# A change to a kernel

A Trainium2 kernel in raw Bass. Each change is traced through the code before it is run; then its result is given, and at the end why.

## The inputs

From the reference program:

~~~python
kernel_name = 'mk_conv_attn_hybrid_d2_conv_nchw512_r4_aa1917'
~~~

The reference program's inputs, by name, type and shape:

~~~text
x: float32 [4, 128, 16, 16]
L0_conv_wf: float32 [32, 128]
L0_conv_bf: float32 [32]
L0_conv_gf: float32 [32]
L0_conv_betaf: float32 [32]
L0_conv_mf: float32 [32]
L0_conv_vf: float32 [32]
L0_conv_wg: float32 [32, 128]
L0_conv_bg: float32 [32]
L0_conv_gg: float32 [32]
L0_conv_betag: float32 [32]
L0_conv_mg: float32 [32]
L0_conv_vg: float32 [32]
L0_conv_wh: float32 [32, 128]
L0_conv_bh: float32 [32]
L0_conv_wv: float32 [128, 32]
L0_conv_bv: float32 [128]
L1_attn_Wk: float32 [128, 128]
L1_attn_bk: float32 [128]
L1_attn_Wq: float32 [128, 128]
L1_attn_bq: float32 [128]
L1_attn_Wv: float32 [128, 128]
L1_attn_bv: float32 [128]
L1_ffn_Wg: float32 [128, 8]
L1_ffn_W1: float32 [8, 128, 512]
L1_ffn_W2: float32 [8, 512, 128]
~~~

## The kernel

This version passes the check below. Parts that the changes do not touch are left out, as marked.

~~~python
import concourse.bass as bass
from concourse import mybir
from contextlib import ExitStack
def conv_attention_moe_kernel(
    nc: bass.Bass,
    x: bass.AP,
    wf: bass.AP, bf: bass.AP, gf: bass.AP, betaf: bass.AP, mf: bass.AP, vf: bass.AP,
    wg: bass.AP, bg: bass.AP, gg: bass.AP, betag: bass.AP, mg: bass.AP, vg: bass.AP,
    wh: bass.AP, bh: bass.AP, wv: bass.AP, bv: bass.AP,
    Wk: bass.AP, bk: bass.AP, Wq: bass.AP, bq: bass.AP, Wv: bass.AP, bvalue: bass.AP,
    Wgate: bass.AP, W1: bass.AP, W2: bass.AP,
    out: bass.AP,
):
    fp32 = mybir.dt.float32
    fp16 = mybir.dt.float16
# ... lines 16 to 23 left out
    P = 128
    A = N // P
    T = B * A
    MID = wf.shape[0]
# ... lines 28 to 37 left out
    XS = 16.0
    WS = 256.0
    x_v = x.rearrange("b c h w -> c b (h w)")
    out_v = out.rearrange("b c h w -> c b (h w)")
    NB = (2 * HN + E * (P - 1)) // P
    NBR = 8
    assert NB - E < NBR
    S = NB * P
    ROW = P + 4
    LOADS = 5
    assert NB % LOADS == 0
    BIG = 1.5 * 2.0 ** 30
    XR, GR, YR = 3, 4, 2
    UNITS = E * FC
    FOUR = 16
    rows_dram = nc.dram_tensor("rows_dram", [S, ROW], fp32).ap()
    def row(v, n=1):
        return v.rearrange("(a n) -> a n", a=n)
    def half(h):
# ... lines 57 to 62 stand in the diff
        tokens:0 convsT:0 bnT:0 convs:0 convs:1 convs:2 foldT:0 convs:3 scores:0 fold:0
        scores:1 tokens:1 probsT:0 branch:0 scores:2 probsT:1 scores:3 mix:0 mix:1 probsT:2
        branch:1 probsT:3 normT:0 mix:2 normT:1 mix:3 keys:0 values:0 keys:1 logits:0
        normT:2 values:1 logits:1 normT:3 keys:2 values:2 read:0 logits:2 keys:3 read:1
        values:3 logits:3 finalT:0 read:2 finalT:1 read:3 route:0 unit:0 unit:1 unit:2
        finalT:2 unit:3 unit:4 unit:5 unit:6 unit:7 unit:8 finalT:3 unit:9 unit:10
        unit:11 route_half:0 unit:12 unit:13 unit:14 unit:15 places:0 unit:16 unit:17 residual:0
        unit:18 unit:19 unit:20 unit:21 unit:22 unit:23 unit:24 unit:25 unit:26 unit:27 unit:28
        unit:29 unit:30 unit:31 turn:0 turn:1"""
    SCALAR_ORDER = """
        tokens_high:0 tokens_high:1 relus:0 relus:1 relus:2 tokens_copy:0 relus:3 exp0:0
        tokens_copy:1 attention_high:0 exp0:1 probsT_copy:0 branch_copy:0 probsT_copy:1
        exp0:2 exp0:3 probsT_copy:2 branch_copy:1 value_bias_high:0 probsT_copy:3
        norm_high:0 weights:0 norm_high:1 keys_copy:0 keys_copy:1 norm_high:2 exp1:0
        norm_high:3 keys_copy:2 exp1:1 weights:1 keys_copy:3 exp1:2 weights:2 exp1:3
        final_copy:0 final_copy:1 unit:0 unit:1 tanh:0 unit:2 weights:3 turned_copy:2 unit:3
        unit:4 unit:5 weights:4 unit:6 unit:7 weights:5 unit:8 turned_copy:3
        weights:6 unit:9 rows_high:2 unit:10 unit:11 rows_high:3 unit:12 unit:13 tanh_half:0
# ... lines 81 to 110 left out
    with ctx:
        def sb(name, shape, dt=fp32):
            return ctx.enter_context(nc.sbuf_tensor(name, shape, dt))
        def sb_in(place, name, shape, dt=fp32):
            return place.enter_context(nc.sbuf_tensor(name, shape, dt))
        def sem(name):
            return ctx.enter_context(nc.semaphore(name))
        bn_rows = sb("bn_rows", [10, MID])
        bn_cols = sb("bn_cols", [3 * MID, 10])
        bias_rows = sb("bias_rows", [2, P])
        bh_row = sb("bh_row", [1, MID])
        bias_cols = sb("bias_cols", [P, 3])
        wf_s = sb("wf_s", [MID, P])
        wg_s = sb("wg_s", [MID, P])
        wh_s = sb("wh_s", [MID, P])
        wv_s = sb("wv_s", [P, MID])
        MK = 3 * MID
        wfgT = sb("wfgT", [P, 2, 3, MID])
        wfgTh = sb("wfgTh", [P, 2, MK], fp16)
# ... lines 130 to 142 stand in the diff
        identb = sb("identb", [P, P], bf16)
        maskb = sb("maskb", [P, P], bf16)
        warm_b = sb("warm_b", [P, 512], bf16)
        ones = sb("ones", [1, P])
        iota_e = sb("iota_e", [P, E])
        power = sb("power", [P, 2])
        qscale = sb("qscale", [P, 2])
        bn_var = sb("bn_var", [MK, 2])
        bn_inv = sb("bn_inv", [MK, 2])
        bn_gain = sb("bn_gain", [MK, 2])
        bn_scale = sb("bn_scale", [MK, 2])
        bn_off = sb("bn_off", [MK, 2])
        bn_move = sb("bn_move", [MK, 2])
        bn_beta = sb("bn_beta", [MK, 2])
        bn_bias = sb("bn_bias", [MK, 2])
        bn_scale_w = sb("bn_scale_w", [MK, 2])
        hv = sb("hv", [P, T, P])
        xb = sb("xb", [P, T, P])
# ... lines 161 to 170 left out
        yTh = sb("yTh", [P, B, N], fp16)
        yTl = sb("yTl", [P, B, N], fp16)
        aw = sb("aw", [P, 3 * P + E])
        awh = sb("awh", [P, 3 * P + E], fp16)
        awl = sb("awl", [P, 3 * P + E], fp16)
# ... lines 176 to 190 left out
        zh = sb("zh", [P, HBT, N], fp16)
        zl = sb("zl", [P, HBT, N], fp16)
# ... lines 193 to 207 left out
        chosen = sb("chosen", [P, HT, E], fp16)
        whole = sb("whole", [P, E])
        before = sb("before", [P, E + 1, E])
# ... lines 211 to 225 left out
        earlier = sb("earlier", [P, P], fp16)
        all_ones = sb("all_ones", [P, P], fp16)
        identh = sb("identh", [P, P], fp16)
        token_row = sb("token_row", [P, HN], fp16)
# ... lines 230 to 235 left out
        row_z = rows[:, :, 0:P].bitcast(fp16)
# ... lines 237 to 239 left out
        W1h = sb("W1h", [P, E, F], fp16)
        W1l = sb("W1l", [P, E, F], fp16)
        W2hl = sb("W2hl", [P, E, FC, 2, P], fp16)
        hidh = sb("hidh", [P, HB, HN], fp16)
        hidl = sb("hidl", [P, HB, HN], fp16)
        with ExitStack() as attention:
            xT = sb_in(attention, "xT", [P, B, N])
            xh = sb_in(attention, "xh", [P, B, N], fp16)
            xl = sb_in(attention, "xl", [P, B, N], fp16)
            fg = sb_in(attention, "fg", [MK, 2, 2, N])
            fg3 = sb_in(attention, "fg3", [MK, B, 2, N], fp16)
            prob0 = sb_in(attention, "prob0", [P, T, N])
            prob0T = sb_in(attention, "prob0T", [P, T, N])
        with ExitStack() as experts:
            xg = sb_in(experts, "xg", [P, NB, ROW])
            zg = sb_in(experts, "zg", [P, XR, 2 * P], fp16)
            spread = sb_in(experts, "spread", [P, GR, HN], fp16)
            outh = sb_in(experts, "outh", [P, YR, P], fp16)
            rest = sb_in(experts, "rest", [P, YR, P])
            outl = sb_in(experts, "outl", [P, YR, P], fp16)
            total = sb_in(experts, "total", [P, B, N])
            hid = sb_in(experts, "hid", [P, HB, HN])
        slot_z = xg[:, :, 0:P].bitcast(fp16)
        slot_meta = xg[:, :, P:ROW]
        bank = [ctx.enter_context(nc.psum_tensor(f"bank{i}", [P, 512], fp32)) for i in range(8)]
        pS = pPT = pU = pYT = pKQ = pL = pR = pZ = bank[0:4]
        pV = [bank[4], bank[5], bank[4], bank[5]]
# ... lines 267 to 270 left out
        pWF, pBN, pWV, pFOLD = bank[2], bank[3], bank[4], bank[6]
# ... lines 272 to 278 left out
        PLACES = slice(HT * E, (2 * HT + 1) * E)
# ... lines 280 to 285 left out
        bias_row_in = sem("bias_row_in")
        attnw_in = sem("attnw_in")
        w_in = [sem(f"w_in{e}") for e in range(E)]
        zero_set = sem("zero_set")
        warm_set = sem("warm_set")
        ident_set = sem("ident_set")
        mask_set = sem("mask_set")
        ones_set = sem("ones_set")
# ... lines 294 to 316 left out
        fold_bias_ready = sem("fold_bias_ready")
# ... lines 318 to 323 left out
        nmax0_ready = sem("nmax0_ready")
        prob0_ready = sem("prob0_ready")
        rec0_ready = sem("rec0_ready")
        pT_done = sem("pT_done")
        prob0T_ready = sem("prob0T_ready")
        u_done = sem("u_done")
        t0_ready = sem("t0_ready")
        st0_ready = sem("st0_ready")
        mv0_ready = sem("mv0_ready")
        ve0_ready = sem("ve0_ready")
        rstd0_ready = sem("rstd0_ready")
        y_ready = sem("y_ready")
        ty_ready = sem("ty_ready")
        yT_done = sem("yT_done")
        yTh_ready = sem("yTh_ready")
        yTl_ready = sem("yTl_ready")
        kq_done = sem("kq_done")
        kq_ready = sem("kq_ready")
# ... lines 342 to 348 stand in the diff
        rec1_ready = sem("rec1_ready")
        vals_ready = sem("vals_ready")
        r_done = sem("r_done")
        t1_ready = sem("t1_ready")
        st1_ready = sem("st1_ready")
        mv1_ready = sem("mv1_ready")
        ve1_ready = sem("ve1_ready")
        rstd1_ready = sem("rstd1_ready")
        z_ready = sem("z_ready")
        zT_done = sem("zT_done")
        zh_ready = sem("zh_ready")
        zl_ready = sem("zl_ready")
        rt_done = sem("rt_done")
        rl_ready = sem("rl_ready")
        top_ready = sem("top_ready")
        topi_ready = sem("topi_ready")
        topf_ready = sem("topf_ready")
        gap_ready = sem("gap_ready")
# ... lines 367 to 427 left out
                    h, e = h - 1, E - 1
                else:
                    e = e - 1
            return h, e, c
        def low_block(n):
            return (low_pool, len(POOL_LOW) + n // 2 + 1) if n % 2 else (low_dve, UNITS - len(POOL_LOW) + n // 2 + 1)
        BN_IN = 16 * 7
        BN_G_IN = 16 * 3
        BIAS_IN = 16 * 3
        ATTNW_IN = 16 * 4
        @block.sync
        def _(sync):
            sync.dma_start(xT[:, half(0), :], x_v[:, half(0), :]).then_inc(x_in[0], 16)
            sync.dma_start(wf_s[:, :], wf).then_inc(wfg_in, 16)
            for k, v in enumerate((bf, gf, betaf, mf, vf, bg, gg)):
                sync.dma_start(bn_rows[k:k + 1, :], row(v)).then_inc(bn_in, 16)
            sync.dma_start(xT[:, half(1), :], x_v[:, half(1), :]).then_inc(x_in[1], 16)
            sync.dma_start(wv_s[:, :], wv).then_inc(wvh_in, 16)
# ... lines 446 to 452 stand in the diff
                sync.dma_start(aw[:, k * P:k * P + w.shape[1]], w).then_inc(attnw_in, 16)
            for e in range(E):
                sync.dma_start(W1f[:, e, :], W1[e, :, :]).then_inc(w_in[e], 16)
                sync.dma_start(W2f[:, e, :].rearrange("p (c d) -> p c d", c=FC),
                               W2[e, :, :].rearrange("(c p) d -> p c d", p=P)).then_inc(w_in[e], 16)
            sync.wait_ge(zero_row_set, 1)
            sync.dma_start(rows_dram.rearrange("(n p) c -> p n c", p=P),
                           zero_row[:, :].unsqueeze(1).broadcast_to([P, NB, ROW])).then_inc(zeros_out, 16)
            sync.wait_ge(scattered, 16 * 2 * HT)
            per = NB // LOADS
            for q in range(LOADS):
                r = slice(q * per, (q + 1) * per)
                sync.dma_start(xg[:, r, :],
                               rows_dram.rearrange("(n p) c -> p n c", p=P)[:, r, :]).then_inc(xg_in[q], 16)
            sync.wait_ge(total_ready, 1)
            sync.dma_start(out_v[:, half(0), :], total[:, half(0), :]).then_inc(out_stored, 16)
            for k in range(HBT):
                sync.wait_ge(total_ready, k + 2)
                sync.dma_start(out_v[:, HBT + k, :], total[:, HBT + k, :]).then_inc(out_stored, 16)
            sync.wait_ge(out_stored, 16 * (1 + HBT))
        @block.gpsimd
        def _(pool):
            pool.memset(warm_b[:, :], 0.0).then_inc(warm_set, 1)
            pool.memset(ident[:, :], 0.0).then_inc(zero_set, 1)
            pool.wait_ge(zero_set, 1)
            pool.affine_select(out=ident[:, :], in_=ident[:, :], compare_op=ALU.not_equal, fill=1.0,
                               base=0, pattern=[[-1, P]], channel_multiplier=1).then_inc(ident_set, 1)
            for k, v in enumerate((betag, mg, vg)):
                pool.dma_start(bn_rows[7 + k:8 + k, :], row(v)).then_inc(bn_g_in, 16)
            pool.memset(power[:, :], -0.5).then_inc(consts_set, 1)
# ... lines 483 to 493 stand in the diff
                               base=0, pattern=[[1, P]], channel_multiplier=-1).then_inc(mask_set, 1)
# ... lines 495 to 500 stand in the diff
                pool.memset(before[:, :, :], 1.0).then_inc(zero_set, 1)
                pool.memset(identh[:, :], 0.0).then_inc(zero_set, 1)
                pool.iota(token_row[:, :], pattern=[[1, HN]], base=1, channel_multiplier=0,
                          allow_small_or_imprecise_dtypes=True).then_inc(slots_set, 1)
                pool.iota(lane_at[:, :], pattern=[[P, E]], base=0, channel_multiplier=0,
                          allow_small_or_imprecise_dtypes=True).then_inc(slots_set, 1)
                pool.iota(block_at[:, :], pattern=[[P, NBR]], base=0, channel_multiplier=0,
                          allow_small_or_imprecise_dtypes=True).then_inc(slots_set, 1)
                pool.iota(slot_id[:, :], pattern=[[P, NB]], base=0, channel_multiplier=1,
# ... lines 510 to 516 stand in the diff
                                   base=-1, pattern=[[1, P]], channel_multiplier=-1).then_inc(slots_set, 1)
                pool.affine_select(out=before[:, :, :], in_=before[:, :, :], compare_op=ALU.is_ge, fill=0.0,
                                   base=-1, pattern=[[1, E + 1], [-1, E]], channel_multiplier=0).then_inc(slots_set, 1)
            def bn_pow(_):
                par = bn_cols[:, :].rearrange("p (w k) -> p w k", k=5)
                pool.wait_ge(bn_cols_ready, 1)
                pool.wait_ge(consts_set, 3)
                pool.tensor_scalar(bn_var[:, :], par[:, :, 4], BN_EPS, None, ALU.add).then_inc(bn_var_ready, 1)
                pool.wait_ge(bn_var_ready, 1)
                pool.tensor_tensor(bn_inv[:, :], bn_var[:, :], power[0:MK, :], ALU.pow).then_inc(bn_inv_ready, 1)
            def rstd(b, mv, ve, rs, mv_ready, ve_ready, rs_ready):
                r = slice(A * b, A * b + A)
                pool.wait_ge(mv_ready, b + 1)
                pool.tensor_scalar(ve[:, r], mv[:, r, 1], LN_EPS, None, ALU.add).then_inc(ve_ready, 1)
                pool.wait_ge(ve_ready, b + 1)
                pool.tensor_tensor(rs[:, r], ve[:, r], power[:, 0:A], ALU.pow).then_inc(rs_ready, 1)
            def rstd_0(b):
                rstd(b, mv0, ve0, rstd0, mv0_ready, ve0_ready, rstd0_ready)
            def residual(b):
                r = slice(A * b, A * b + A)
# ... lines 537 to 568 left out
            def branches_low(b):
                pool.wait_ge(fgh_ready, b + 1)
                for w, r in ((0, 2), (1, 1)):
                    q = slice(r * MID, (r + 1) * MID)
# ... lines 573 to 576 left out
            def weights_scale(e):
                pool.wait_ge(w_in[e], 32)
                for w in (W1f, W2f):
                    pool.tensor_scalar(w[:, e, :], w[:, e, :], WS, None, ALU.mult).then_inc(ws_ready, 1)
# ... lines 581 to 587 left out
                        pool.tensor_tensor(W2hl[:, e, :, 1, :], w[:, e, :].rearrange("p (c d) -> p c d", c=FC),
                                           W2hl[:, e, :, 0, :], ALU.subtract).then_inc(wl_pool, 1)
            steps = {"weights_scale": weights_scale, "first_weights_low": first_weights_low,
                     "branches_low": branches_low, "bn_pow": bn_pow, "rstd0": rstd_0,
                     "residual": residual, "rstd1": rstd_1, "slot_constants": slot_constants, "scatter": scatter,
                     "unit": lambda n: unit(0, n // FC, n % FC, n // FC % 2)}
            for step, k in in_order(GPSIMD_ORDER):
                steps[step](k)
            for n in range(NB):
                block_low(n)
        @block.scalar
        def _(act):
            act.dma_start(wg_s[:, :], wg).then_inc(wfg_in, 16)
            def tokens_high(h):
                act.wait_ge(x_in[h], 16)
                act.activation(xh[:, half(h), :], xT[:, half(h), :], ACT.Copy).then_inc(xh_ready, 1)
            def attention_high(_):
                act.wait_ge(attnw_in, ATTNW_IN)
# ... lines 606 to 612 stand in the diff
                act.wait_ge(xT_done, h + 1)
                act.activation(xb[:, r, :].rearrange("p t n -> p (t n)"), pX[h][:, :],
                               ACT.Copy).then_inc(xb_ready, 1)
            def branch_copy(h):
                r = slice(h * HT, (h + 1) * HT)
                act.wait_ge(hv_done, h + 1)
                act.activation(hv[:, r, :].rearrange("p t n -> p (t n)"), pHV[h][:, :], ACT.Copy,
                               scale=1.0 / WS).then_inc(hv_ready, 1)
            def relus(b):
                act.wait_ge(fg_done, b + 1)
                act.wait_ge(bn_ready, 1)
                if b >= 2:
                    act.wait_ge(fg3_ready, b - 1)
                for w in range(2):
                    last = act.activation(fg[:, b % 2, w, :], pFG[b][0:MK, w * N:(w + 1) * N], ACT.Relu,
                                          bias=bn_bias[0:MK, w:w + 1], scale=bn_scale_w[0:MK, w:w + 1])
                last.then_inc(fg_ready, 1)
            def exp_0(b):
# ... lines 631 to 635 left out
            def probsT_copy(b):
                act.wait_ge(pT_done, b + 1)
                act.activation(prob0T[:, A * b:A * b + A, :].rearrange("p a n -> p (a n)"),
                               pPT[b][:, :], ACT.Copy).then_inc(prob0T_ready, 1)
            def norm_high(b):
                act.wait_ge(yT_done, b + 1)
                act.activation(yTh[:, b, :], pYT[b][:, 0:N], ACT.Copy, scale=XS).then_inc(yTh_ready, 1)
            def keys_copy(b):
                act.wait_ge(kq_done, b + 1)
                act.activation(kT[:, b, :], pKQ[b][:, 0:N], ACT.Identity,
                               scale=1.0 / (XS * WS), bias=bias_cols[:, 0:1]).then_inc(kq_ready, 1)
                act.activation(qT[:, b, :], pKQ[b][:, N:2 * N], ACT.Identity,
                               scale=1.0 / (XS * WS), bias=bias_cols[:, 1:2]).then_inc(kq_ready, 1)
# ... lines 649 to 655 left out
            def final_copy(b):
                act.wait_ge(zT_done, b + 1)
                act.activation(zh[:, b, :], pZ[b][:, 0:N], ACT.Copy, scale=XS).then_inc(zh_ready, 1)
            def turned_copy(b):
                act.wait_ge(zT_done, b + 1)
                act.activation(zT[:, b - HBT, :], pZ[b][:, 0:N], ACT.Copy).then_inc(zT_ready, 1)
            def rows_high(b):
                r = slice(A * (b - HBT), A * (b - HBT) + A)
                act.wait_ge(z_ready, b + 1)
                act.activation(row_z[:, r, 0:P], z[:, A * b:A * b + A, :], ACT.Copy,
                               scale=XS).then_inc(rows_high_ready, 1)
            def tanhs(h, scale=0.5 / (XS * WS)):
# ... lines 668 to 672 left out
            def block(n):
# ... lines 674 to 676 left out
                act.activation(hidh[:, n % HB, :], pUP[n % 2][:, :], ACT.Silu,
                               scale=1.0 / (XS * WS)).then_inc(high_ready, 1)
                act.activation(hid[:, n % HB, :], pUP[n % 2][:, :], ACT.Silu,
                               scale=1.0 / (XS * WS)).then_inc(hid_ready, 1)
                if n >= 2:
                    out_high(n - 2)
                if n == 4:
                    act.wait_ge(accT_done, 1)
                    act.activation(total[:, half(0), :].rearrange("p b n -> p (b n)"), pOUT[:, :],
                                   ACT.Copy).then_inc(total_ready, 1)
            def out_high(n):
# ... lines 688 to 691 left out
                act.activation(outh[:, n % YR, :], pDN[n % 2][:, 0:P], ACT.Copy,
                               scale=slot_gate[:, n:n + 1]).then_inc(outh_ready, 1)
            def total_copy():
                act.wait_ge(sum_done, NB)
                for k in range(HBT):
                    act.activation(total[:, HBT + k, :], pSUM[:, k * N:(k + 1) * N], ACT.Copy).then_inc(total_ready, 1)
            def weights(e):
                for k, (whi, w) in enumerate(((W1h[:, e, :], W1f[:, e, :]),
# ... lines 700 to 704 left out
                    act.activation(whi, w, ACT.Copy,
                                   scale=1.0 if e < POOL_WEIGHTS else WS).then_inc(wh_ready, 1)
            def unit(h, e, c, parity):
# ... lines 708 to 711 left out
                act.activation(hidh[:, c, :], up_bank(n)[:, :], ACT.Silu,
                               scale=1.0 / (XS * WS)).then_inc(high_ready, 1)
                full = hid[:, c, :] if n < FOUR else up_bank(n)[:, :]
                act.activation(full, up_bank(n)[:, :], ACT.Silu, scale=1.0 / (XS * WS)).then_inc(hid_ready, 1)
# ... lines 716 to 730 left out
        def _(dve):
            def convs_copy(_):
                dve.wait_ge(wfT_done, 1)
                src = pWF[:, 0:2 * MID].rearrange("p (w m) -> p w m", w=2)
                for r in range(3):
                    last = dve.tensor_scalar(wfgT[:, :, r, :], src, WS, None, ALU.mult)
# ... lines 737 to 744 left out
            def bn_copy(_):
                dve.wait_ge(bnT_done, 1)
                dve.tensor_copy(bn_cols[:, :], pBN[0:3 * MID, 0:10]).then_inc(bn_cols_ready, 1)
                dve.wait_ge(consts_set, 3)
                dve.wait_ge(bn_cols_ready, 1)
                par = bn_cols[:, :].rearrange("p (w k) -> p w k", k=5)
                dve.tensor_tensor(bn_gain[:, :], par[:, :, 1], qscale[0:MK, :], ALU.mult).then_inc(bn_step, 1)
                dve.tensor_tensor(bn_off[:, :], par[:, :, 0], par[:, :, 3], ALU.subtract).then_inc(bn_step, 1)
                dve.tensor_tensor(bn_beta[:, :], par[:, :, 2], qscale[0:MK, :], ALU.mult).then_inc(bn_step, 1)
            def bn_fold(_):
                dve.wait_ge(bn_inv_ready, 1)
                dve.wait_ge(bn_step, 3)
                dve.tensor_tensor(bn_scale[:, :], bn_inv[:, :], bn_gain[:, :], ALU.mult).then_inc(bn_step, 1)
                dve.wait_ge(bn_step, 4)
                dve.tensor_tensor(bn_move[:, :], bn_off[:, :], bn_scale[:, :], ALU.mult).then_inc(bn_step, 1)
                dve.wait_ge(bn_step, 5)
                dve.tensor_scalar(bn_scale_w[:, :], bn_scale[:, :], 1.0 / WS, None, ALU.mult).then_inc(bn_step, 1)
                dve.wait_ge(bn_step, 6)
                dve.tensor_tensor(bn_bias[:, :], bn_move[:, :], bn_beta[:, :], ALU.add).then_inc(bn_ready, 1)
            def tokens_split(h):
                dve.wait_ge(xh_ready, h + 1)
                dve.tensor_tensor(xl[:, half(h), :], xT[:, half(h), :], xh[:, half(h), :],
# ... lines 767 to 774 stand in the diff
                dve.scalar_tensor_tensor(out=awl[:, :], in0=aw[:, :], scalar=WS, in1=awh[:, :],
                                         op0=ALU.mult, op1=ALU.subtract).then_inc(awl_ready, 1)
            def branches_high(b):
                dve.wait_ge(fg_ready, b + 1)
                dve.tensor_copy(fg3[:, b, :, :].rearrange("p w n -> p (w n)"),
                                fg[:, b % 2, :, :].rearrange("p w n -> p (w n)")).then_inc(fgh_ready, 1)
            def fold_prepare(_):
                dve.wait_ge(wvT_done, 1)
                dve.tensor_copy(bias_cols[:, 0:2], pWV[:, P:P + 2]).then_inc(wvT_ready, 1)
                dve.tensor_copy(bias_cols[0:MID, 2:3], pWV[0:MID, P + 2:P + 3]).then_inc(wvT_ready, 1)
                dve.tensor_copy(wvT[:, :], pWV[0:MID, 0:P]).then_inc(wvT_ready, 1)
# ... lines 786 to 798 stand in the diff
                dve.tensor_reduce(nmax0[:, A * b:A * b + A], pS[b][:, :].rearrange("p (a n) -> p a n", a=A),
                                  AX.X, ALU.max, negate=True).then_inc(nmax0_ready, 1)
            def stats(b, src, st, src_ready, count, st_ready):
                dve.wait_ge(src_ready, count)
                for i in range(A * b, A * b + A):
                    last = dve.bn_stats(st[:, i, :], src[:, i, :])
                last.then_inc(st_ready, 1)
            def aggregate(b, st, mv, st_ready, mv_ready):
                dve.wait_ge(st_ready, b + 1)
                for i in range(A * b, A * b + A):
                    last = dve.bn_aggr(mv[:, i, :], st[:, i, :])
                last.then_inc(mv_ready, 1)
            def normalize(b, src, mv, rs, dst, mv_ready, rs_ready, dst_ready):
                dve.wait_ge(mv_ready, b + 1)
                dve.wait_ge(rs_ready, b + 1)
                for i in range(A * b, A * b + A):
                    last = dve.tensor_scalar(dst[:, i, :], src[:, i, :], mv[:, i, 0:1], rs[:, i:i + 1],
                                             ALU.subtract, ALU.mult)
# ... lines 817 to 820 left out
            def add_0(b):
# ... lines 822 to 824 left out
                for a in range(A):
                    i = A * b + a
                    dve.scalar_tensor_tensor(out=t0[:, i, :], in0=pU[b][:, a * P:(a + 1) * P],
                                             scalar=rec0[:, i:i + 1], in1=xb[:, i, :],
                                             op0=ALU.mult, op1=ALU.add).then_inc(t0_ready, 1)
# ... lines 830 to 835 left out
            def normT_copy(b):
                dve.wait_ge(yTh_ready, b + 1)
                dve.scalar_tensor_tensor(out=yTl[:, b, :], in0=pYT[b][:, 0:N], scalar=XS, in1=yTh[:, b, :],
                                         op0=ALU.mult, op1=ALU.subtract).then_inc(yTl_ready, 1)
# ... lines 840 to 849 left out
            def scale_values(b):
                dve.wait_ge(rec1_ready, b + 1)
                dve.wait_ge(v_done, b + 1)
                for a in range(A):
                    i = A * b + a
                    last = dve.tensor_scalar(vals[:, i, :], pV[b][:, a * P:(a + 1) * P], rec1[:, i:i + 1],
                                             float(P) ** -0.5 / (XS * WS), ALU.mult, ALU.mult)
# ... lines 857 to 870 left out
            def tokens_low(b):
                dve.wait_ge(zh_ready, b + 1)
                dve.scalar_tensor_tensor(out=zl[:, b, :], in0=pZ[b][:, 0:N], scalar=XS, in1=zh[:, b, :],
                                         op0=ALU.mult, op1=ALU.subtract).then_inc(zl_ready, 1)
# ... lines 875 to 877 left out
            def top_two(_):
                r = slice(0, HT)
# ... lines 880 to 886 left out
            def one_hots(_):
# ... lines 888 to 891 left out
                lane = iota_e[:, :].unsqueeze(1).broadcast_to([P, HT, E])
                dve.tensor_tensor(oh1[:, :, :], topf[:, :, 0:1].broadcast_to([P, HT, E]), lane,
                                  ALU.is_equal).then_inc(oh_ready, 1)
                dve.tensor_tensor(oh2[:, :, :], topf[:, :, 1:2].broadcast_to([P, HT, E]), lane,
                                  ALU.is_equal).then_inc(oh_ready, 1)
            def gate_tokens(_):
                r = slice(0, HT)
                dve.wait_ge(tanh_ready, 1)
                dve.tensor_scalar(g1[:, :, :], tanh[:, r, :], -0.5 / WS, 0.5 / WS, ALU.mult, ALU.add).then_inc(g_ready, 1)
                dve.tensor_scalar(g2[:, :, :], tanh[:, r, :], 0.5 / WS, 0.5 / WS, ALU.mult, ALU.add).then_inc(g_ready, 1)
                dve.wait_ge(g_ready, 2)
                dve.wait_ge(oh_ready, 2)
                dve.tensor_tensor(gw1[:, :, :], oh1[:, :, :], g1[:, :, :].broadcast_to([P, HT, E]),
                                  ALU.mult).then_inc(gw_ready, 1)
                dve.tensor_tensor(gw2[:, :, :], oh2[:, :, :], g2[:, :, :].broadcast_to([P, HT, E]),
                                  ALU.mult).then_inc(gw_ready, 1)
                dve.wait_ge(gw_ready, 2)
                dve.tensor_tensor(gate[:, :, :], gw1[:, :, :], gw2[:, :, :], ALU.add).then_inc(gate_ready, 1)
            def rows_low(b):
                r = slice(A * (b - HBT), A * (b - HBT) + A)
                dve.wait_ge(rows_high_ready, b - HBT + 1)
                dve.scalar_tensor_tensor(out=row_z[:, r, P:2 * P], in0=z[:, A * b:A * b + A, :], scalar=XS,
                                         in1=row_z[:, r, 0:P], op0=ALU.mult,
                                         op1=ALU.subtract).then_inc(rows_low_ready, 1)
            def top_two_half(_):
                r = slice(HT, 2 * HT)
# ... lines 918 to 925 left out
            def chosen_experts(_):
                dve.wait_ge(topi_ready, 2 * HT)
                index = topi[:, HT:2 * HT, 0:2].rearrange("p t k -> p k t").unsqueeze(3).broadcast_to([P, 2, HT, E])
                lane = iota_e[:, :].unsqueeze(1).unsqueeze(1).broadcast_to([P, 2, HT, E])
# ... lines 930 to 932 left out
            def gate_slots(_):
                dve.wait_ge(tanh_ready, 2)
                dve.tensor_scalar(row_meta[:, :, 1], tanh[:, HT:2 * HT, 0], -0.5 / WS, 0.5 / WS, ALU.mult,
                                  ALU.add).then_inc(meta_ready, 1)
                dve.tensor_scalar(row_meta[:, :, 2], tanh[:, HT:2 * HT, 0], 1.0 / WS, None,
                                  ALU.mult).then_inc(meta_ready, 1)
            def first_slots(_):
# ... lines 940 to 944 left out
                dve.tensor_tensor(near[:, :, :], ranks, lane_at[:, :].unsqueeze(1).broadcast_to([P, HT, E]),
# ... lines 946 to 949 left out
                dve.tensor_tensor(fill[:, :, :], rounded[:, :].unsqueeze(1).broadcast_to([P, E + 1, E]),
                                  before[:, :, :], ALU.mult).then_inc(slot_step, 1)
# ... lines 952 to 956 left out
            def slots(_):
                ranks = pRT[1][:, HT * E:2 * HT * E].rearrange("p (t e) -> p t e", t=HT)
                dve.wait_ge(slot_step, 5)
                dve.scalar_tensor_tensor(out=moved[:, :, :], in0=ranks, scalar=float(P),
                                         in1=beyond[:, :].unsqueeze(1).broadcast_to([P, HT, E]),
                                         op0=ALU.is_ge, op1=ALU.mult).then_inc(slot_step, 1)
# ... lines 963 to 965 left out
                dve.tensor_tensor(place_of[:, :, :, :], oh[:, :, :, :],
                                  place[:, :, :].unsqueeze(1).broadcast_to([P, 2, HT, E]),
                                  ALU.mult).then_inc(slot_step, 1)
# ... lines 969 to 973 left out
            def blocks(_):
                dve.wait_ge(first_ready, 1)
                dve.tensor_tensor(passed[:, :, :], block_at[:, :].unsqueeze(2).broadcast_to([1, NBR, E - 1]),
                                  first[0:1, 1:E].unsqueeze(1).broadcast_to([1, NBR, E - 1]),
# ... lines 978 to 981 left out
            def slot_gates(_):
# ... lines 983 to 987 left out
                dve.tensor_tensor(more[:, :], second[:, :], slot_meta[:, :, 2], ALU.mult).then_inc(slot_step, 1)
# ... lines 989 to 1002 left out
            def out_low(n):
# ... lines 1004 to 1007 left out
                dve.scalar_tensor_tensor(out=rest[:, n % YR, :], in0=pDN[n % 2][:, 0:P], scalar=g,
                                         in1=outh[:, n % YR, :], op0=ALU.mult,
                                         op1=ALU.subtract).then_inc(rest_ready, 1)
                dve.wait_ge(rest_ready, n + 1)
                dve.scalar_tensor_tensor(out=outl[:, n % YR, :], in0=pDN[n % 2][:, P:2 * P], scalar=g,
                                         in1=rest[:, n % YR, :], op0=ALU.mult,
# ... lines 1014 to 1028 left out
            def weights_low(e):
                for k, (wl, w, whi) in enumerate(((W1l, W1f, W1h), (None, W2f, None))):
                    dve.wait_ge(wh_ready, 2 * e + k + 1)
                    if k == 0:
                        dve.scalar_tensor_tensor(out=wl[:, e, :], in0=w[:, e, :], scalar=WS, in1=whi[:, e, :],
                                                 op0=ALU.mult, op1=ALU.subtract).then_inc(wl_ready, 1)
                    else:
                        dve.scalar_tensor_tensor(out=W2hl[:, e, :, 1, :],
                                                 in0=w[:, e, :].rearrange("p (c d) -> p c d", c=FC), scalar=WS,
                                                 in1=W2hl[:, e, :, 0, :], op0=ALU.mult,
                                                 op1=ALU.subtract).then_inc(wl_ready, 1)
            def gate_output(e):
# ... lines 1041 to 1044 left out
                for i in range(HT):
                    dve.scalar_tensor_tensor(out=acc[:, i, :], in0=pDN[e % 2][:, i * P:(i + 1) * P],
                                             scalar=gate[:, i, e:e + 1], in1=(acc if e else t1)[:, i, :],
                                             op0=ALU.mult, op1=ALU.add).then_inc(acc_added, 1)
# ... lines 1049 to 1081 left out
        def _(pe):
# ... lines 1083 to 1086 left out
            def convsT(_):
                pe.wait_ge(ident_set, 1)
                pe.wait_ge(wfg_in, 32)
                pe.transpose(pWF[:, 0:MID], wf_s[:, :], ident[0:MID, 0:MID])
                pe.transpose(pWF[:, MID:2 * MID], wg_s[:, :], ident[0:MID, 0:MID]).then_inc(wfT_done, 1)
# ... lines 1092 to 1103 left out
                last.then_inc(fg_done, 1)
            def bnT(_):
                pe.wait_ge(ident_set, 1)
                pe.wait_ge(bn_in, BN_IN)
                pe.wait_ge(bn_g_in, BN_G_IN)
                for r in range(3):
                    last = pe.matmul(pBN[r * MID:(r + 1) * MID, 0:10], bn_rows[:, :], ident[0:10, 0:10],
                                     start=True, stop=True)
                last.then_inc(bnT_done, 1)
            def foldT(_):
                pe.wait_ge(ident_set, 1)
                pe.wait_ge(wvh_in, 32)
                pe.wait_ge(bias_in, BIAS_IN)
                pe.transpose(pWV[:, P:P + 2], bias_rows[0:2, :], ident[0:2, 0:2])
                pe.transpose(pWV[0:MID, P + 2:P + 3], bh_row[:, :], ident[0:1, 0:1])
                pe.transpose(pWV[0:MID, 0:P], wv_s[:, :], ident[:, :]).then_inc(wvT_done, 1)
            def fold_convs(_):
                pe.wait_ge(wvT_ready, 3)
# ... lines 1122 to 1129 stand in the diff
                pe.wait_ge(x_in[h], 16)
                if h == 1:
                    pe.wait_ge(wvT_ready, 3)
                for i in range(HT):
                    b, a = h * HBT + i // A, i % A
                    last = pe.transpose(pX[h][:, i * P:(i + 1) * P], xT[:, b, a * P:(a + 1) * P], ident[:, :])
                last.then_inc(xT_done, 1)
            def branch(h):
                if h == 1:
# ... lines 1139 to 1152 stand in the diff
                for a in range(A):
                    last = pe.matmul(pS[b][:, a * N:(a + 1) * N], fg3[:, b, 0, a * P:(a + 1) * P],
                                     fg3[:, b, 1, :], start=True, stop=True)
                last.then_inc(s_done, 1)
            def probsT(b):
                pe.wait_ge(prob0_ready, A * (b + 1))
                for j in range(A):
                    for a in range(A):
                        col = j * N + a * P
                        last = pe.transpose(pPT[b][:, col:col + P],
                                            prob0[:, A * b + a, j * P:(j + 1) * P], ident[:, :])
                last.then_inc(pT_done, 1)
            def mix(b):
                pe.wait_ge(prob0T_ready, b + 1)
                pe.wait_ge(hv_ready, b // HBT + 1)
                for a in range(A):
                    for j in range(A):
                        last = pe.matmul(pU[b][:, a * P:(a + 1) * P],
                                         prob0T[:, A * b + j, a * P:(a + 1) * P], hv[:, A * b + j, :],
                                         start=(j == 0), stop=(j == A - 1))
                last.then_inc(u_done, 1)
            def normT(b):
                pe.wait_ge(y_ready, b + 1)
                for a in range(A):
                    last = pe.transpose(pYT[b][:, a * P:(a + 1) * P], y[:, A * b + a, :], ident[:, :])
                last.then_inc(yT_done, 1)
            def keys(b):
                pe.wait_ge(awl_ready, 1)
                pe.wait_ge(yTl_ready, b + 1)
                split_product(pKQ[b][:, 0:N], awh[:, 0:P], awl[:, 0:P], yTh[:, b, :], yTl[:, b, :])
                split_product(pKQ[b][:, N:2 * N], awh[:, P:2 * P], awl[:, P:2 * P],
                              yTh[:, b, :], yTl[:, b, :]).then_inc(kq_done, 1)
# ... lines 1185 to 1197 stand in the diff
                pe.wait_ge(ident_set, 2)
                pe.wait_ge(kq_ready, 2 * (b + 1))
                for a in range(A):
                    lo, hi = (0, N) if a == 0 else (N, LW)
                    pe.matmul(pL[b][:, lo:hi], kT[:, b, a * P:(a + 1) * P], qT[:, b, a * P:N],
                              start=True, stop=False)
                    last = pe.matmul(pL[b][:, lo:lo + P], identb[:, :], maskb[:, :],
                                     start=False, stop=True)
                last.then_inc(l_done, 1)
            def read(b):
                pe.wait_ge(prob1_ready, A * (b + 1))
                pe.wait_ge(vals_ready, b + 1)
                pe.matmul(pR[b][:, 0:P], prob1[:, b, 0:P], vals[:, A * b, :], start=True, stop=True)
                pe.matmul(pR[b][:, P:2 * P], prob1[:, b, P:N], vals[:, A * b, :], start=True, stop=False)
                pe.matmul(pR[b][:, P:2 * P], prob1[:, b, N:LW], vals[:, A * b + 1, :], start=False,
                          stop=True).then_inc(r_done, 1)
            def finalT(b):
                pe.wait_ge(z_ready, b + 1)
# ... lines 1216 to 1219 left out
            def route(_):
                pe.wait_ge(hv_ready, NH)
                for i in range(HT):
                    b, a = i // A, i % A
                    pe.wait_ge(zl_ready, b + 1)
                    t = slice(a * P, (a + 1) * P)
# ... lines 1226 to 1235 left out
            def places(_):
# ... lines 1237 to 1241 left out
                for i in range(HT):
                    last = pe.matmul(o[:, i + 1:HT + 1, :], all_ones[:, :],
                                     chosen[:, i:i + 1, :].broadcast_to([P, HT - i, E]),
# ... lines 1245 to 1267 left out
            def up_block(n):
# ... lines 1269 to 1273 left out
                for c in range(FC):
                    ch = slice(c * P, (c + 1) * P)
# ... lines 1276 to 1317 left out
            def down(e, c):
# ... lines 1319 to 1325 left out
                for i in range(HT):
                    t = slice(i * P, (i + 1) * P)
# ... lines 1328 to 1332 left out
                for i in range(HT):
                    t = slice(i * P, (i + 1) * P)
# ... lines 1335 to 1343 left out
            def unit(h, e, c, parity):
# ... lines 1345 to 1356 left out
                ch = slice(c * P, (c + 1) * P)
# ... lines 1358 to 1406 left out
~~~

## The check

Each version is built for the chip and then run in the instruction-level simulator with its race detector on. The run must end, and the outputs must be finite and agree with the reference within bounds. A version can fail by a data race, a semaphore race, a deadlock, NaN or inf, wrong values, a read of memory that it has not written, or a refusal by the build. The simulator fills memory that was never written with NaN and refuses most reads of bytes that still belong to an earlier tile.

## Change 1, to the kernel above

~~~diff
--- before.py
+++ after.py
@@ -57,6 +57,7 @@
         return slice(h * HBT, (h + 1) * HBT)
     LAG = 3
     HB = 4
+    LOW = 32
     POOL_WEIGHTS = 2
     POOL_LOW = tuple((e, c) for e in range(4) for c in (0, 2))
     TENSOR_ORDER = """
@@ -130,13 +131,11 @@
         wfgTl = sb("wfgTl", [P, 2, MK], fp16)
         wvT = sb("wvT", [MID, P])
         bv_row = sb("bv_row", [1, P])
-        bvalue_row = sb("bvalue_row", [1, P])
-        fold_bias_h = sb("fold_bias_h", [1, P], fp16)
-        fold_bias_l = sb("fold_bias_l", [1, P], fp16)
-        ones_h = sb("ones_h", [1, P], fp16)
-        sixteen = sb("sixteen", [1, P], fp16)
-        value_bias_h = sb("value_bias_h", [1, P], fp16)
-        value_bias_l = sb("value_bias_l", [1, P], fp16)
+        bvalue_rows = sb("bvalue_rows", [P, P])
+        fold_bias = sb("fold_bias", [P, P], fp16)
+        value_bias = sb("value_bias", [P, P], fp16)
+        two_ones = sb("two_ones", [P, P], fp16)
+        two_sixteens = sb("two_sixteens", [P, P], fp16)
         foldh = sb("foldh", [P, P], fp16)
         foldl = sb("foldl", [P, P], fp16)
         ident = sb("ident", [P, P])
@@ -342,7 +341,8 @@
         v_done = sem("v_done")
         value_bias_h_ready = sem("value_bias_h_ready")
         value_bias_l_ready = sem("value_bias_l_ready")
-        sixteen_set = sem("sixteen_set")
+        two_ones_set = sem("two_ones_set")
+        two_sixteens_set = sem("two_sixteens_set")
         l_done = sem("l_done")
         nmax1_ready = sem("nmax1_ready")
         prob1_ready = sem("prob1_ready")
@@ -446,7 +446,7 @@
             sync.dma_start(wh_s[:, :], wh).then_inc(wvh_in, 16)
             sync.dma_start(bh_row[:, :], row(bh)).then_inc(bias_in, 16)
             sync.dma_start(bv_row[:, :], row(bv)).then_inc(bias_row_in, 16)
-            sync.dma_start(bvalue_row[:, :], row(bvalue)).then_inc(bias_row_in, 16)
+            sync.dma_start(bvalue_rows[:, :], row(bvalue).broadcast_to([P, P])).then_inc(bias_row_in, 16)
             sync.dma_start(bias_rows[0:1, :], row(bk)).then_inc(bias_in, 16)
             sync.dma_start(bias_rows[1:2, :], row(bq)).then_inc(bias_in, 16)
             for k, w in enumerate((Wk, Wq, Wv, Wgate)):
@@ -483,11 +483,14 @@
             pool.memset(qscale[:, 0:1], float(MID) ** -0.5).then_inc(consts_set, 1)
             pool.memset(qscale[:, 1:2], 1.0).then_inc(consts_set, 1)
             pool.memset(ones[:, :], 1.0).then_inc(ones_set, 1)
-            pool.memset(ones_h[:, :], 1.0).then_inc(ones_set, 1)
-            pool.memset(sixteen[:, :], XS).then_inc(sixteen_set, 1)
             pool.memset(identb[:, :], 0.0).then_inc(zero_set, 1)
             pool.memset(maskb[:, :], 0.0).then_inc(zero_set, 1)
-            pool.wait_ge(zero_set, 3)
+            pool.memset(two_ones[:, :], 0.0).then_inc(zero_set, 1)
+            pool.memset(two_sixteens[:, :], 0.0).then_inc(zero_set, 1)
+            pool.wait_ge(zero_set, 5)
+            for k in (0, LOW):
+                pool.memset(two_ones[k:k + 1, :], 1.0).then_inc(two_ones_set, 1)
+            pool.wait_ge(two_ones_set, 2)
             pool.affine_select(out=identb[:, :], in_=identb[:, :], compare_op=ALU.not_equal, fill=1.0,
                                base=0, pattern=[[-1, P]], channel_multiplier=1).then_inc(ident_set, 1)
             pool.affine_select(out=maskb[:, :], in_=maskb[:, :], compare_op=ALU.is_ge, fill=NEG,
@@ -495,6 +498,9 @@
             pool.iota(iota_e[:, :], pattern=[[1, E]], base=0, channel_multiplier=0,
                       allow_small_or_imprecise_dtypes=True).then_inc(iota_set, 1)
             def slot_constants(_):
+                for k in (0, LOW):
+                    pool.memset(two_sixteens[k:k + 1, :], XS).then_inc(two_sixteens_set, 1)
+                pool.wait_ge(two_sixteens_set, 2)
                 pool.memset(zero_row[:, :], 0.0).then_inc(zero_row_set, 1)
                 pool.memset(all_ones[:, :], 1.0).then_inc(slots_set, 1)
                 pool.memset(earlier[:, :], 1.0).then_inc(zero_set, 1)
@@ -510,7 +516,7 @@
                           allow_small_or_imprecise_dtypes=True).then_inc(slots_set, 1)
                 pool.iota(row_meta[:, :, 0:1], pattern=[[P, HT], [1, 1]], base=1, channel_multiplier=1,
                           allow_small_or_imprecise_dtypes=True).then_inc(token_set, 1)
-                pool.wait_ge(zero_set, 6)
+                pool.wait_ge(zero_set, 8)
                 pool.affine_select(out=identh[:, :], in_=identh[:, :], compare_op=ALU.not_equal, fill=1.0,
                                    base=0, pattern=[[-1, P]], channel_multiplier=1).then_inc(identh_ready, 1)
                 pool.affine_select(out=earlier[:, :], in_=earlier[:, :], compare_op=ALU.is_ge, fill=0.0,
@@ -606,7 +612,7 @@
                 act.activation(awh[:, :], aw[:, :], ACT.Copy, scale=WS).then_inc(awh_ready, 1)
             def value_bias_high(_):
                 act.wait_ge(bias_row_in, 32)
-                act.activation(value_bias_h[:, :], bvalue_row[:, :], ACT.Copy,
+                act.activation(value_bias[:, :], bvalue_rows[:, :], ACT.Copy,
                                scale=WS).then_inc(value_bias_h_ready, 1)
             def tokens_copy(h):
                 r = slice(h * HT, (h + 1) * HT)
@@ -767,8 +773,9 @@
                                   ALU.subtract).then_inc(xl_ready, 1)
             def value_bias_low(_):
                 dve.wait_ge(value_bias_h_ready, 1)
-                dve.scalar_tensor_tensor(out=value_bias_l[:, :], in0=bvalue_row[:, :], scalar=WS,
-                                         in1=value_bias_h[:, :], op0=ALU.mult,
+                low = slice(LOW, 2 * LOW)
+                dve.scalar_tensor_tensor(out=value_bias[low, :], in0=bvalue_rows[low, :], scalar=WS,
+                                         in1=value_bias[low, :], op0=ALU.mult,
                                          op1=ALU.subtract).then_inc(value_bias_l_ready, 1)
             def attention_low(_):
                 dve.wait_ge(awh_ready, 1)
@@ -786,13 +793,14 @@
             def fold_copy(_):
                 dve.wait_ge(fold_done, 1)
                 dve.tensor_scalar(foldh[:, :], pFOLD[:, 0:P], WS, None, ALU.mult).then_inc(foldh_ready, 1)
-                dve.tensor_scalar(fold_bias_h[:, :], pFOLD[0:1, P:2 * P], WS, None, ALU.mult).then_inc(fold_bias_ready, 1)
+                dve.tensor_scalar(fold_bias[:, :], pFOLD[:, P:2 * P], WS, None, ALU.mult).then_inc(fold_bias_ready, 1)
                 dve.wait_ge(foldh_ready, 1)
                 dve.scalar_tensor_tensor(out=foldl[:, :], in0=pFOLD[:, 0:P], scalar=WS, in1=foldh[:, :],
                                          op0=ALU.mult, op1=ALU.subtract).then_inc(foldl_ready, 1)
                 dve.wait_ge(fold_bias_ready, 1)
-                dve.scalar_tensor_tensor(out=fold_bias_l[:, :], in0=pFOLD[0:1, P:2 * P], scalar=WS,
-                                         in1=fold_bias_h[:, :], op0=ALU.mult,
+                low = slice(LOW, 2 * LOW)
+                dve.scalar_tensor_tensor(out=fold_bias[low, :], in0=pFOLD[low, P:2 * P], scalar=WS,
+                                         in1=fold_bias[low, :], op0=ALU.mult,
                                          op1=ALU.subtract).then_inc(fold_bias_ready, 1)
             def max_0(b):
                 dve.wait_ge(s_done, b + 1)
@@ -1122,8 +1130,9 @@
                 pe.matmul(pFOLD[:, 0:P], wh_s[:, :], wvT[:, :], start=True, stop=True)
                 pe.wait_ge(ones_set, 1)
                 pe.wait_ge(bias_row_in, 32)
-                pe.matmul(pFOLD[0:1, P:2 * P], bias_cols[0:MID, 2:3], wvT[:, :], start=True, stop=False)
-                pe.matmul(pFOLD[0:1, P:2 * P], ones[0:1, 0:1], bv_row[:, :], start=False,
+                pe.matmul(pFOLD[:, P:2 * P], bias_cols[0:MID, 2:3].broadcast_to([MID, P]), wvT[:, :], start=True,
+                          stop=False)
+                pe.matmul(pFOLD[:, P:2 * P], ones[0:1, :], bv_row[:, :], start=False,
                           stop=True).then_inc(fold_done, 1)
             def tokens(h):
                 pe.wait_ge(ident_set, 1)
@@ -1139,14 +1148,13 @@
                     pe.wait_ge(hv_ready, 1)
                 pe.wait_ge(foldl_ready, 1)
                 pe.wait_ge(fold_bias_ready, 2)
-                pe.wait_ge(ones_set, 2)
+                pe.wait_ge(two_ones_set, 2)
                 pe.wait_ge(xl_ready, h + 1)
                 for i in range(HT):
                     b, t = h * HBT + i // A, slice(i % A * P, (i % A + 1) * P)
                     o = pHV[h][:, i * P:(i + 1) * P]
                     split_product(o, xh[:, b, t], xl[:, b, t], foldh[:, :], foldl[:, :], last=False)
-                    pe.matmul(o, ones_h[:, :], fold_bias_h[:, :], start=False, stop=False)
-                    last = pe.matmul(o, ones_h[:, :], fold_bias_l[:, :], start=False, stop=True)
+                    last = pe.matmul(o, two_ones[:, :], fold_bias[:, :], start=False, stop=True)
                 last.then_inc(hv_done, 1)
             def scores(b):
                 pe.wait_ge(fg3_ready, b + 1)
@@ -1185,13 +1193,12 @@
             def values(b):
                 pe.wait_ge(*((vals_ready, b - 1) if b >= 2 else (xb_ready, 2 - b)))
                 pe.wait_ge(value_bias_l_ready, 1)
-                pe.wait_ge(sixteen_set, 1)
+                pe.wait_ge(two_sixteens_set, 2)
                 for a in range(A):
                     t = slice(a * P, (a + 1) * P)
                     split_product(pV[b][:, t], yTh[:, b, t], yTl[:, b, t],
                                   awh[:, 2 * P:3 * P], awl[:, 2 * P:3 * P], last=False)
-                    pe.matmul(pV[b][:, t], sixteen[:, :], value_bias_h[:, :], start=False, stop=False)
-                    last = pe.matmul(pV[b][:, t], sixteen[:, :], value_bias_l[:, :], start=False, stop=True)
+                    last = pe.matmul(pV[b][:, t], two_sixteens[:, :], value_bias[:, :], start=False, stop=True)
                 last.then_inc(v_done, 1)
             def logits(b):
                 pe.wait_ge(mask_set, 1)
~~~

### Trace

**1. Hunks in order.**
- `LOW = 32` is added.
- Six one-row buffers go (`bvalue_row`, `fold_bias_h/l`, `ones_h`, `sixteen`, `value_bias_h/l`). Five [128,128] ones come: `bvalue_rows` in fp32, and `fold_bias`, `value_bias`, `two_ones`, `two_sixteens` in fp16.
- `sixteen_set` becomes `two_ones_set` and `two_sixteens_set`.
- The `bvalue` load becomes a 128-row broadcast on `bias_row_in`.
- Pool prologue: two zero memsets are added, the `zero_set` wait goes 3 to 5, and rows 0 and 32 of `two_ones` are set to 1.
- `slot_constants`: rows 0 and 32 of `two_sixteens` are set to 16, and the later wait goes 6 to 8.
- `value_bias_high`, `value_bias_low` and `fold_copy` work on 128 rows, with the low part in rows 32..63.
- `fold_convs` makes the bias on 128 partitions of `pFOLD` (bank 6).
- `branch` and `values` replace two K=1 matmuls by one K=128 matmul each.

**2. Space.** A one-row buffer reserves its bytes on every partition. Removed: 512 + 6*256 = 2048 bytes. Added: 512 + 4*256 = 1536 bytes. The footprint falls by 512 bytes per partition.

**3. `zero_set` counts.** `ident` gives 1, and the first wait is for 1. Then `identb`, `maskb`, `two_ones` and `two_sixteens` bring it to 5, and `pool.wait_ge(zero_set, 5)` needs all of them. In `slot_constants`, `earlier`, `before` and `identh` bring it to 8, and the wait asks for 8. Each wait equals the total issued so far, so no subset of increments can satisfy it early.

**4. Overlapping Pool memsets.** Could the row-0 and row-32 writes collide with the zero fill? The Trainium skill's GPSIMD page says that consecutive Pool instructions do not order the eight cores against each other. The wait for 5 stands between the fills and the `two_ones` row writes, and it also precedes every step of `GPSIMD_ORDER`, so the `two_sixteens` rows are covered as well. Rows 0 and 32 are disjoint, each with one increment: `two_ones_set` ends at 2, `two_sixteens_set` at 2. Partition starts 0 and 32 are quadrant boundaries.

**5. `ones_set`.** It now receives one increment instead of two. `fold_convs` waits for 1, and the printed wait for 2 in `branch` is replaced by `two_ones_set, 2`. No printed line still waits for a second increment.

**6. The broadcast load.** `row(bvalue)` is [1,128]; `.broadcast_to([P, P])` repeats the source, and each destination element is named once. `bias_row_in` still receives 16 + 16, and both waiters ask for 32, the full total.

**7. `fold_convs`.** The first bias matmul has stationary `bias_cols[0:MID, 2:3].broadcast_to([MID, P])`, moving `wvT` [MID,128], and output [128,128]. Is a zero-step stationary operand legal? It steps partitions through dim 0 and elements by 0 within a row, which the operand form encodes. Rows 0..MID-1 of column 2 and all of `wvT` are written before `wvT_ready` reaches 3, which the function waits for. The second matmul has `ones[0:1, :]` [1,128] against `bv_row` [1,128]: K=1, with the same output. Both operands are fp32.
The `start=True` clears bank 6 bits in all four quadrants, where formerly it was one. The group in columns 0:P had already ended with `stop=True`, and clearing bits leaves data alone. The next matmul adds on columns P:2P, whose bits the start matmul set. Every output row therefore holds the same folded bias.

**8. `fold_copy`.** `fold_bias[:, :]` takes 256*bias on all 128 rows, raising `fold_bias_ready` to 1. The low op reads `pFOLD[low, P:2 * P]` and `fold_bias[low, :]`, and writes `fold_bias[low, :]`, where `low` is 32..63. Same-engine read-after-write is guarded by `dve.wait_ge(fold_bias_ready, 1)`. The in-place output has exactly the input's pattern, with no shifted overlap, so each element is read before its own write. Only one tensor input is in PSUM. Afterwards row 0 holds the high part, row 32 the low part, and all other rows are finite.

**9. `branch`.** Column m of `two_ones` is 1 at rows 0 and 32 and 0 elsewhere, so the product is high + low, with zeros times finite values elsewhere. No NaN can enter, since all 128 rows of both operands are written. The scale agrees: `foldh` and `fold_bias` both carry 256. The last matmul has `stop=True` and `last` now names it; `split_product(..., last=False)` leaves the group open as before. `fold_bias_ready` 2 orders both DVE writes ahead.

**10. Value bias.** ACT writes all rows of `value_bias` after the load. DVE waits `value_bias_h_ready` and rewrites rows 32..63; its two SBUF inputs both start at partition 32, so the cross-quadrant hang rule does not apply. PE waits `value_bias_l_ready`, which follows the ACT write transitively. 16 * 256 * bias matches the `XS * WS` scale that `scale_values` divides out.

**11. Moved producer.** `sixteen` was set in the prologue; `two_sixteens` is filled in `slot_constants`, and `values` waits for 2. Could that close a cycle? `values:0` precedes `read:0`, and anything Pool does after `read`, such as `rstd1`, must not stand ahead of `slot_constants`. `GPSIMD_ORDER` is left out. The new lines open `slot_constants` and wait only on Pool's own increments, so a cycle needs that step to sit behind work that depends on `values`. The printed lines do not place it there.

**12. Later writers of bank 6.** `branch` waits `foldl_ready` 1 and `fold_bias_ready` 2, which the final `pFOLD` reads raise. The low read is on partitions 32..63 instead of 0, with the same completion increment, so later PE work gated on it stays ordered after the read.

**13. Weighing.** No printed line gives a race, an unwritten read or a wrong sum. The riskiest new access is the K=128 read of `two_sixteens` in `values`; `pe.wait_ge(two_sixteens_set, 2)`, with the earlier `zero_set` wait for 5, closes it for data. The remaining doubt is a deadlock should `slot_constants` come late in the unseen order. The forecast is a pass.

Verdict before the run: it passes the check (chance of passing: 86 in 100).

### Result

The version passed the check. It also gave the right result on a Trainium2 chip.

## Why change 1 passed

A near version failed with a data race:

~~~text
RaceCondition: Serialization hazard (Pool instruction with Q7 core 0 writing SBUF partitions 32-47 then Pool instruction with Q7 core 2 writing SBUF partitions 32-47): the earlier instruction is Pool instruction #21 and engine Pool is only synchronized with Pool instructions through #19 when the current instruction issues; two Q7 cores both reading, or both writing, the same 16 SBUF partitions at the same time can corrupt data and hang the Pool engine (seen on trn2 hardware). Make the Pool engine wait for the earlier instruction's completion before it issues the current one.
Earlier instruction:
[cut]
~~~

From that version to this one:

~~~diff
--- before.py
+++ after.py
@@ -491,4 +491,5 @@
             for k in (0, LOW):
                 pool.memset(two_ones[k:k + 1, :], 1.0).then_inc(two_ones_set, 1)
+            pool.wait_ge(two_ones_set, 2)
             pool.affine_select(out=identb[:, :], in_=identb[:, :], compare_op=ALU.not_equal, fill=1.0,
                                base=0, pattern=[[-1, P]], channel_multiplier=1).then_inc(ident_set, 1)
@@ -500,4 +501,5 @@
                 for k in (0, LOW):
                     pool.memset(two_sixteens[k:k + 1, :], XS).then_inc(two_sixteens_set, 1)
+                pool.wait_ge(two_sixteens_set, 2)
                 pool.memset(zero_row[:, :], 0.0).then_inc(zero_row_set, 1)
                 pool.memset(all_ones[:, :], 1.0).then_inc(slots_set, 1)
~~~

The easiest place to break it is the pair of one-row memsets, `pool.memset(two_ones[k:k + 1, :], 1.0)` for k 0 and 32. Q7 cores are counted from an operand's start partition, so the memset at 32 runs on core 0 in the block 32-47. The next full-height Pool instruction, `pool.affine_select(out=identb[:, :], ...)`, covers 32-47 with core 2. The tensors differ, but the partitions are the same.

The rule comes from the message: two Q7 cores both writing, or both reading, the same 16 partitions at once can corrupt data and hang the Pool engine. The GPSIMD page supplies the mechanism: a core starts the next instruction while other cores may still be writing.

Here `pool.wait_ge(two_ones_set, 2)` makes Pool wait for both row writes. In `slot_constants`, `pool.wait_ge(two_sixteens_set, 2)` does so before `pool.memset(zero_row[:, :], 0.0)`. The near version lacks exactly these waits and was refused for core 0 then core 2 on 32-47. The message as printed names no tensors; the likely pair is the row-32 memset of `two_ones`, then the `identb` select. Whether the second wait alone would have been missed is not run.

In the other direction, `pool.wait_ge(zero_set, 5)` orders the 128-row zero fills before the `two_ones` row writes.

The trace in hindsight. The forecast was right. Step 4 came closest: it cited the GPSIMD page's rule and closed the fill-before-row order through the wait for 5. It stopped at overlapping bytes and did not ask about the full-height instruction after the row-32 memset, nor quote the two waits that protect it. Step 13 therefore named the K=128 read as riskiest and missed the hazard the near version met.

Step 1 is false in "Six one-row buffers go": the diff removes seven. Step 2's 2048 bytes, 512 + 6*256, already counts seven.

Step 11 rested on the left-out `GPSIMD_ORDER`; the result settles its deadlock doubt, since the version ended correctly in the check and on the chip.

To carry over. When a Pool memset is added at a nonzero start partition, find which Q7 core serves each 16-partition block there and in neighbouring Pool instructions, and check for a completion wait wherever the cores differ, even if the tensors are unrelated.
